# A change to a kernel

A Trainium2 kernel in raw Bass. Each change is traced through the code before it is run; then its result is given, and at the end why.

## The inputs

From the reference program:

~~~python
kernel_name = 'mk_decoder_postln_d1_seqx_r4_a7d312'
~~~

The reference program's inputs, by name, type and shape:

~~~text
x: float32 [16, 128, 256]
ctx_1024: float32 [16, 128, 256]
L0_attn_A: float32 [64, 64]
L0_attn_Bw: float32 [64, 256]
L0_attn_Bb: float32 [64]
L0_attn_Cw: float32 [256, 64]
L0_attn_Cb: float32 [256]
L0_attn_Dw: float32 [256, 256]
L0_attn_Db: float32 [256]
L0_attn_W_ih: float32 [384, 256]
L0_attn_b_ih: float32 [384]
L0_attn_W_hh: float32 [384, 128]
L0_attn_b_hh: float32 [384]
L0_attn_proj_w: float32 [256, 128]
L0_attn_proj_b: float32 [256]
L0_attn_gate_w: float32 [2, 256]
L0_attn_gate_b: float32 [2]
L0_xattn_Wq: float32 [256, 256]
L0_xattn_Wk: float32 [256, 256]
L0_xattn_Wv: float32 [256, 256]
L0_ffn_gate_w: float32 [256, 8]
L0_ffn_gate_b: float32 [8]
L0_ffn_w1: float32 [8, 256, 1024]
L0_ffn_b1: float32 [8, 1024]
L0_ffn_w2: float32 [8, 1024, 256]
L0_ffn_b2: float32 [8, 256]
~~~

## The kernel

This version passes the check below. Parts that the changes do not touch are left out, as marked.

~~~python
from contextlib import ExitStack
import concourse.bass as bass
from concourse import mybir
F32 = mybir.dt.float32
U32 = mybir.dt.uint32
F16 = mybir.dt.float16
BF16 = mybir.dt.bfloat16
ALU = mybir.AluOpType
ACT = mybir.ActivationFunctionType
AX = mybir.AxisListType
B, N, D = 16, 128, 256
SSM, RNN = 64, 128
FF, E = 1024, 8
S = B * N
CAP = int(1.25 * S / E)
CT = -(-CAP // 128)
P = 128
ST = P // B
TILES = S // P
# ... lines 20 to 25 stand in the diff
W_UP = 2.0 ** 11
TINY = 1e-24
PAIRS = ((0, 0), (1, 0), (0, 1))
# ... lines 29 to 31 left out
PIECES = ("k0", "k1", "k2", "k3", "k4", "k5", "v0", "v1", "k6", "v2", "k7", "v3", "v4", "v5", "v6", "v7")
# ... lines 33 to 39 left out
                  ("iota", E), ("tok", TILES)):
    CC[_name] = (_at, _at + _w)
    _at += _w
# ... lines 43 to 50 stand in the diff
        def sem(name):
            return ctx.enter_context(nc.semaphore(name))
        cst = sb("cst", [P, CW])
# ... lines 54 to 81 left out
        mhalf = sb("mhalf", [P, 4])
        epst = sb("epst", [P, 2])
# ... lines 84 to 89 left out
        h1 = sb("h1", [RNN, 2 * B], F16)
        h2 = sb("h2", [RNN, B], F16)
        nb = sb("nb", [RNN, 2 * B])
# ... lines 93 to 99 stand in the diff
            for d_ in dims:
                w *= d_
            ap = a[:, at:at + w]
            return ap if len(dims) == 1 else ap.rearrange("p (a b) -> p a b", a=dims[0])
        ctxb = view(arena[0], 0, HD, S)
        kT = view(arena[1], 0, HD, S)
        vt = view(arena[2], 0, B, D)
        ktm = view(arena3, 0, 4, 512)
# ... lines 108 to 138 left out
        x2 = sb("x2", [P, TILES, D])
        lg = sb("lg", [P, TILES, E])
        mx = sb("mx", [P, TILES])
        pe_ = sb("pe_", [P, TILES, E])
        top = sb("top", [P, TILES, 8])
# ... lines 144 to 153 left out
        slu = sb("slu", [P, 2, TILES], U32)
        lo = sb("lo", [P, 2, TILES], F16)
# ... lines 156 to 167 stand in the diff
        w2t = [view(wbuf, (2 * j + 1) * HD * FF, FK, D) for j in range(2)]
        wparts = [[arena[1][:, i * 2048:(i + 1) * 2048].bitcast(F16) for i in range(2)],
# ... lines 170 to 177 left out
        wscl = [sb(f"wscl{j}", [P, 2]) for j in range(2)]
        wprod = [sb(f"wprod{j}", [P, 1]) for j in range(2)]
# ... lines 180 to 204 stand in the diff
        FB = bank[4]
        QB = bank[5]
        TB = bank[6]
        SC = bank[7]
        NW = 2 * ST * B
        names = ("w_hh w_k w_v w_rec w_fin w_att w_late c_load ctx_load0 ctx_load1 ctx_load2 ctx_load3 xin0 xin1 xfin0 xfin1 xres0 xres1 "
                 "init_v init_p wsplit bsplit k_mm k_mul k_rot v_mm v_copy wsqs csqs nsum cguard nrm_done inv_done scl_done gcent "
                 "kv_hi kv_lo "
                 "in_done rz_ready ns_ready r_ready sg_ready npre_ready n_ready zh_ready h1_done hist_done h2_done hs_done "
# ... lines 214 to 221 stand in the diff
        def od(ap):
            return ap.rearrange("p (c two) -> p c two", two=2)[:, :, 1]
        def k_products(i):
            return ktm if i % 2 == 0 else x2[:].rearrange("p k d -> p (k d)")[:, 0:2048].rearrange("p (a b) -> p a b", a=4)
# ... lines 226 to 239 left out
        def _(sp):
            def load_in(k, j, first=False):
                if not first:
                    sp.wait_ge(q["in_done"], k - 1)
                sp.dma_start(xin_t[j][:], xT_d[:, :, bass.ts(k, P)]).then_inc(q[f"xin{j}"], 16)
            def load_fin(k, j, first=False):
                if not first:
                    sp.wait_ge(q["fuse_b"], k - 1)
                sp.dma_start(xfin_t[j][:], xT_d[:, :, bass.ts(k, P)]).then_inc(q[f"xfin{j}"], 16)
                sp.dma_start(xres[j][:], xtok[bass.ts(k, P), :]).then_inc(q[f"xres{j}"], 16)
# ... lines 250 to 258 left out
            for i in range(4):
                sp.dma_start(ctxb[:, :, bass.ts(i, 512)], ctxT_d[:, :, bass.ts(i, 512)]).then_inc(q[f"ctx_load{i}"], 16)
# ... lines 261 to 263 left out
                if i == 1:
# ... lines 265 to 268 left out
                    sp.dma_start(gb[:], gate_b.to_broadcast([P, 2])).then_inc(q["w_fin"], 16)
# ... lines 270 to 273 left out
            sp.dma_start(rgbt[:], rgb.to_broadcast([P, E])).then_inc(q["w_late"], 16)
# ... lines 275 to 277 left out
            for e in range(2):
                sp.dma_start(w1t[e], w1_d[:, e]).then_inc(q[f"w1l{e}"], 16)
# ... lines 280 to 286 stand in the diff
                load_in(2 * g + 3, 1)
                load_fin(2 * g + 3, 1)
            inputs(0)
            inputs(1)
# ... lines 291 to 298 stand in the diff
                    sp.wait_ge(q["w_lo"], 4 * e + 2)
# ... lines 300 to 316 stand in the diff
                pool.wait_ge(q["k_mul"], 4 * (i + 1))
                t = k_products(i)
                pool.tensor_tensor(kT[:, 0, bass.ts(i, 512)], t[:, 0, :], t[:, 1, :], ALU.subtract).then_inc(q["k_rot"], 1)
                pool.tensor_tensor(kT[:, 1, bass.ts(i, 512)], t[:, 2, :], t[:, 3, :], ALU.add).then_inc(q["k_rot"], 1)
            def rstd(var, eps, out_, ready, done, scratch, n):
                pool.wait_ge(var, n)
                pool.tensor_tensor(scratch[0], scratch[1], epst[:, 0:scratch[0].shape[-1]], ALU.add).then_inc(eps, 1)
                pool.wait_ge(eps, n)
                pool.tensor_tensor(out_, scratch[0], mhalf[:, 0:scratch[0].shape[-1]], ALU.pow).then_inc(done, 1)
# ... lines 326 to 331 left out
            def q_low(c):
                for h in range(HD):
                    pool.wait_ge(q["qh_ready"], 2 * c + h + 1)
                    pool.tensor_tensor(qp[1][:, h].rearrange("p b t -> p t b"), qr[:, h, :].rearrange("p (t b) -> p t b", b=B),
                                       qp[0][:, h].rearrange("p b t -> p t b"), ALU.subtract).then_inc(q["ql_ready"], 1)
            def ret_low(c):
                pool.wait_ge(q["rh_ready"], c + 1)
                pool.tensor_tensor(rp[1][:], ret[:], rp[0][:], ALU.subtract).then_inc(q["rl_ready"], 1)
            def rstd_2(c):
                rstd(q["var2"], q["eps2"], rs2[:], None, q["rstd2"], (ve2[:], mv2[:, :, 1]), c + 1)
            def iteration(g, A, M):
                if A:
                    rstd_1(2 * g - 2)
# ... lines 345 to 354 stand in the diff
                    rot_q(g - 1)
                if M:
                    rstd_2(g - 2)
                if A:
                    q_low(g - 1)
            pool.memset(ones[:], 1.0).then_inc(q["init_p"], 1)
            pool.memset(mhalf[:], -0.5).then_inc(q["init_p"], 1)
            pool.memset(epst[:], EPS).then_inc(q["init_p"], 1)
            pool.wait_ge(q["init_v"], INIT_V)
            pool.wait_ge(q["init_p"], INIT_P)
# ... lines 365 to 368 left out
            pool.tensor_tensor(inv[:], nrm[:], mhalf[:], ALU.pow).then_inc(q["inv_done"], 1)
# ... lines 370 to 377 left out
            rstd_2(CHUNKS - 1)
            for j in range(2):
                w = slice(j * TILES, (j + 1) * TILES)
                pool.wait_ge(q["hi1_ready"], j + 1)
                pool.tensor_tensor(hit[:, w, :], hi1[:, w, :], con("tok").unsqueeze(2).to_broadcast([P, TILES, E * CT]),
                                   ALU.mult).then_inc(q["hit_ready"], 1)
            def norms(e):
                pool.wait_ge(q["wnrm_ready"], 2 * e + 2)
# ... lines 386 to 391 stand in the diff
                    yield c, min(P, CAP - c * P), slice(e * CT + c, e * CT + c + 1)
# ... lines 393 to 439 stand in the diff
                t = CH * g + ST * j + s
                act.wait_ge(q["rz_ready"], t + 1)
# ... lines 442 to 445 left out
            def gates(n):
                act.wait_ge(q["fin_ready"], n + 1)
                for i in range(2):
                    nc.scalar.activation(gxs[:, i:i + 1], TB[:, i:i + 1], ACT.Sigmoid, bias=gb[:, i:i + 1]).then_inc(q["gx_ready"], 1)
# ... lines 450 to 536 left out
            def squares(e, j, i):
                for p in range(4):
# ... lines 539 to 543 left out
                    nc.scalar.activation(wjunk[p % 2].rearrange("p (a b) -> p a b", a=src.shape[1]), src, ACT.Square,
                                         accum_out=wsum2[j][:, p // 2, p % 2:p % 2 + 1]).then_inc(q["wsq_ready"], 1)
                act.wait_ge(q["wsq_ready"], 5 * e + 3)
                nc.scalar.activation(wjunk[0][:, 0:FK], b1t[:, bass.ds(e * FK, FK)], ACT.Square,
                                     accum_out=wsum2[j][:, 0, 2:3]).then_inc(q["wsq_ready"], 1)
            def w_high(e, j, p):
                if p == 0:
                    act.wait_ge(q["wscl_ready"], 4 * e + 1)
                nc.scalar.activation(quarter(w1p[j][0], w2p[j][0], p), quarter(w1t[j], w2t[j], p), ACT.Copy,
                                     scale=wscl[j][:, p // 2:p // 2 + 1]).then_inc(q["w_hi"], 1)
            def exponentials(part, a, b):
                act.wait_ge(q["rt"], RT_EXP[part])
                nc.scalar.activation(pe_[:, a:b, :], pe_[:, a:b, :], ACT.Exp).then_inc(q["ract"], 1)
# ... lines 557 to 564 left out
            def rows_high(e, j):
                act.wait_ge(q["xtr_ready"], e + 1)
                for h in range(HD):
                    nc.scalar.copy(xp[j][0][:, h, :], bank[h][:, 0:CAP]).then_inc(q["xhi_ready"], 1)
            def hidden(e, j, f):
                act.wait_ge(q["h_mm"], FK * e + f + 1)
                if f == 0:
                    act.wait_ge(q["wscl_ready"], 4 * e + 4)
                if f >= 4:
                    act.wait_ge(q["h_lo"], FK * e + f - 3)
                nc.scalar.activation(h32[:, f % 4, :], bank[2 + f % 4][:, 0:CAP], ACT.Relu,
                                     bias=b1s[j][:, f:f + 1]).then_inc(q["h32_ready"], 1)
            def expert(i, j):
# ... lines 578 to 585 left out
                if not last:
                    w_high(e + 1, 1 - j, 2)
# ... lines 588 to 593 stand in the diff
                                         bias=b2t[:, bass.ds(e * HD + h, 1)]).then_inc(q["yT_ready"], 1)
            for p in range(4):
                w_high(0, 0, p)
            rows_high(0, 0)
            with act.Fori(0, E // 2 - 1) as i:
                for j in range(2):
# ... lines 600 to 620 stand in the diff
                return nc.tensor.matmul(out_, lhsT, rhs, start=start, stop=stop, skip_group_check=True)
            def in_a(n, j):
                pe.wait_ge(q[f"xin{j}"], 16 * ((n - j) // 2 + 1) if isinstance(n, int) else 8 * n + (16 - 8 * j))
                mm(RZ[j][:, 0:NW], bzq[:, 0:RNN], bst[:, 0:NW], True, False)
                mm(NS[j][:, 0:NW], bzq[:, 0:RNN], bst[:, NW:2 * NW], True, False)
# ... lines 626 to 636 left out
            def rec(g, j, s):
                t = CH * g + ST * j + s
                pj, ps = prev(j, s)
# ... lines 640 to 655 left out
            def fin_a(n, j):
                pe.wait_ge(q[f"xfin{j}"], 16 * ((n - j) // 2 + 1) if isinstance(n, int) else 8 * n + (16 - 8 * j))
# ... lines 658 to 796 left out
            pe.wait_ge(q["init_v"], INIT_V)
            pe.wait_ge(q["init_p"], INIT_P)
# ... lines 799 to 828 left out
            pe.wait_ge(q["rt"], RT_CUM)
# ... lines 830 to 833 left out
            def norms(e, j, bk=1):
                pe.wait_ge(q["wsq_ready"], 5 * e + 5)
                mm(bank[bk][:, 384:390], ones[:], wsum2[j][:].rearrange("p w k -> p (w k)")).then_inc(q["wnsum"], 1)
            norms(0, 0, 6)
            ps = bank[1]
            for n in range(2 * TILES):
                if n % TILES == 0:
# ... lines 841 to 849 stand in the diff
                if free:
                    pe.wait_ge(q["yt_ready"], 2 * e - 4)
                if not (isinstance(e, int) and e == 0):
                    pe.wait_ge(q["wnrm_ready"], 2 * e + 1)
                for c in range(CT):
                    m = min(P, CAP - c * P)
                    for h in range(HD):
                        last = nc.tensor.transpose(bank[h][:, c * P:c * P + m], xe[j][0:m, c, h * P:(h + 1) * P], ident[0:m, 0:m])
                last.then_inc(q["xtr_ready"], 1)
            def hidden(e, j, f):
                if f >= 4:
                    pe.wait_ge(q["h32_ready"], FK * e + f - 3)
                if f % 4 == 0:
                    pe.wait_ge(q["w_lo"], 4 * e + f // 4 + 1)
# ... lines 864 to 867 left out
                last.then_inc(q["h_mm"], 1)
            def results_T(e):
                pe.wait_ge(q["yT_ready"], 2 * e + 2)
                for c in range(CT):
                    m = min(P, CAP - c * P)
                    for h in range(HD):
                        w = c * D + h * P
                        last = nc.tensor.transpose(bank[w // 512][0:m, w % 512:w % 512 + P], yT[:, h, c * P:c * P + m], ident)
                last.then_inc(q["ytr_ready"], 1)
            def expert(i, j, first=False, last_=False):
                e = 2 * i + j
                pe.wait_ge(q["xlo_ready"], 2 * e + 2)
                for f in range(FK):
                    hidden(e, j, f)
                    if f == 1 and not last_:
# ... lines 883 to 888 stand in the diff
                    pe.wait_ge(q["yT_ready"], 2 * e)
                for f in range(FK):
                    pe.wait_ge(q["h_lo"], FK * e + f + 1)
                    if f % 4 == 0:
                        pe.wait_ge(q["w_lo"], 4 * e + f // 4 + 3)
                    for h in range(HD):
# ... lines 895 to 905 stand in the diff
            rows_T(0, 0, 0, False)
            expert(0, 0, True)
# ... lines 908 to 913 left out
            pe.wait_ge(q["yt_ready"], 2 * E - 2)
            results_T(E - 1)
        @block.vector
        def _(dve):
            def rec(g, j, s):
                t = CH * g + ST * j + s
                pj, ps = prev(j, s)
                dve.wait_ge(q["ns_ready"], t + 1)
                dve.wait_ge(q["r_ready"], t + 1)
                nc.vector.tensor_tensor_scan(ub[:], rzb[:, 0:2 * B], NS[j][:, s * 32:s * 32 + 32], 0.0,
                                             ALU.mult, ALU.add).then_inc(q["npre_ready"], 1)
                nc.vector.tensor_scalar(ev(mb[:]), od(rzb[:, 2 * B:4 * B]), -1.0, 1.0, ALU.mult, ALU.add)
                nc.vector.tensor_tensor(od(mb[:]), od(rzb[:, 2 * B:4 * B]), h_of(pj, ps), ALU.mult).then_inc(q["zh_ready"], 1)
                dve.wait_ge(q["sg_ready"], t + 1)
                nc.vector.tensor_tensor(hsb[j][0:SSM, s * B:(s + 1) * B], RZ[j][0:SSM, NW + s * B:NW + (s + 1) * B], sgb[:],
                                        ALU.mult).then_inc(q["hs_done"], 1)
                dve.wait_ge(q["zh_ready"], t + 1)
                dve.wait_ge(q["n_ready"], t + 1)
                nc.vector.tensor_tensor_scan(h1[:], nb[:], mb[:], 0.0, ALU.mult, ALU.add).then_inc(q["h1_done"], 1)
                nc.vector.tensor_tensor_scan(hist[j][:, s * 32:(s + 1) * 32], nb[:], mb[:], 0.0, ALU.mult, ALU.add).then_inc(q["hist_done"], 1)
                dve.wait_ge(q["hist_done"], t + 1)
                nc.vector.tensor_tensor(h2[:], h_of(j, s), od(h1[:]), ALU.subtract).then_inc(q["h2_done"], 1)
            def fuse(n, j, part):
                if part == 0:
                    dve.wait_ge(q["gx_ready"], 2 * n + 2)
                    dve.wait_ge(q[f"xres{j}"], 16 * ((n - j) // 2 + 1) if isinstance(n, int) else 8 * n + (16 - 8 * j))
                    nc.vector.scalar_tensor_tensor(s1a[:], FB[:, 0:D], gxs[:, 0:1], xres[j][:], ALU.mult, ALU.add).then_inc(q["fuse_a"], 1)
                else:
                    dve.wait_ge(q["fuse_a"], n + 1)
                    nc.vector.scalar_tensor_tensor(s1b[:], FB[:, D:2 * D], gxs[:, 1:2], s1a[:], ALU.mult, ALU.add).then_inc(q["fuse_b"], 1)
            def stats_1(n):
                dve.wait_ge(q["fuse_b"], n + 1)
                nc.vector.bn_stats(st1[:], s1b[:]).then_inc(q["stat1"], 1)
                dve.wait_ge(q["init_v"], INIT_V)
# ... lines 948 to 1034 left out
            def low(n):
                i = int(PIECES[n][1:])
                dve.wait_ge(q["kv_hi"], n + 1)
                if PIECES[n][0] == "k":
                    w = bass.ts(i // 2, 512)
                    dst, src, first, k = kp[1][:, i % 2, w], kT[:, i % 2, w], kp[0][:, i % 2, w], 1
                else:
                    w = slice(2 * i, 2 * i + 2)
                    dst, src, first, k = vp[1][:, w, :], vt[:, w, :], vp[0][:, w, :], 2
# ... lines 1044 to 1093 left out
            nc.vector.memset(rzb[:], 0.0).then_inc(q["init_v"], 1)
            nc.vector.memset(nb[:], 0.0).then_inc(q["init_v"], 1)
            nc.vector.memset(hist[1][:], 0.0).then_inc(q["init_v"], 1)
            nc.vector.memset(hsb[1][0:SSM, :], 0.0).then_inc(q["init_v"], 1)
# ... lines 1098 to 1103 stand in the diff
            dve.wait_ge(q["w_hh"], 32)
            nc.vector.tensor_copy(bzp[:], bz[:]).then_inc(q["bsplit"], 1)
            nc.vector.tensor_copy(whp[0][:], whh[:]).then_inc(q["wsplit"], 1)
            dve.wait_ge(q["bsplit"], 1)
            nc.vector.tensor_tensor(bzr, bz[:], bzp[:], ALU.subtract).then_inc(q["bsplit"], 1)
            dve.wait_ge(q["wsplit"], 1)
            nc.vector.tensor_tensor(whr, whh[:], whp[0][:], ALU.subtract).then_inc(q["wsplit"], 1)
# ... lines 1111 to 1115 left out
            nc.vector.tensor_tensor(bzq[64:96, :], bzr[64:96, :], bzq[64:96, :], ALU.subtract).then_inc(q["bsplit"], 1)
# ... lines 1117 to 1119 left out
            nc.vector.tensor_tensor(whp[2][:], whr, whp[1][:], ALU.subtract).then_inc(q["wsplit"], 1)
            dve.wait_ge(q["init_p"], INIT_P)
# ... lines 1122 to 1138 left out
            def then(ins):
                step[0] += 1
                ins.then_inc(q["rt"], 1)
                dve.wait_ge(q["rt"], step[0])
            def soften(a, b, part):
# ... lines 1144 to 1151 left out
                then(nc.vector.tensor_reduce(mx[:, t], pe_[:, t, :], AX.X, ALU.add))
                then(nc.vector.reciprocal(mx[:, t], mx[:, t]))
                then(nc.vector.tensor_tensor(pe_[:, t, :], pe_[:, t, :], bk(mx[:, t]), ALU.mult))
            def choose(a, b):
                for k in range(a, b):
                    last = nc.vector.max(top[:, k, :], pe_[:, k, :])
                then(last)
# ... lines 1159 to 1164 stand in the diff
            q_low(c)
            residual(c - 1, 0)
            residual(c - 1, 1)
# ... lines 1168 to 1173 stand in the diff
                logits(c - 1, j)
                norm_2(c - 1, j)
# ... lines 1176 to 1184 left out
            for j in range(2):
                last = nc.vector.tensor_tensor(oh[j][:], topf[:, :, j].unsqueeze(1).to_broadcast([P, E, TILES]),
                                               con("iota").unsqueeze(2).to_broadcast([P, E, TILES]), ALU.is_equal)
            then(last)
            then(nc.vector.tensor_tensor(msk[:], oh[0][:], oh[1][:], ALU.add))
            then(nc.vector.tensor_tensor_scan(cum[:].rearrange("p e k -> p (e k)"), con("keep"), msk[:].rearrange("p e k -> p (e k)"),
                                              0.0, ALU.mult, ALU.add))
            nc.vector.tensor_tensor(pre[:], cum[:], msk[:], ALU.subtract)
            then(nc.vector.tensor_tensor(suf[:], cum[:, :, TILES - 1:TILES].to_broadcast([P, E, TILES]), cum[:], ALU.subtract))
# ... lines 1194 to 1199 stand in the diff
            then(nc.vector.tensor_tensor(rk[:], R, con("slot0").rearrange("p (e k) -> p e k", k=TILES), ALU.add))
            then(nc.vector.tensor_tensor(rk[:], rk[:], ov[:], ALU.add))
            for j in range(2):
                last = nc.vector.tensor_tensor(oh[j][:], oh[j][:], rk[:], ALU.mult)
            then(last)
            for j in range(2):
                last = nc.vector.tensor_reduce(slf[:, j, :], oh[j][:].rearrange("p e k -> p k e"), AX.X, ALU.add)
# ... lines 1207 to 1210 left out
            nc.vector.tensor_tensor(hi[:], slf[:], lo[:], ALU.subtract).then_inc(q["hi_ready"], 1)
            dve.wait_ge(q["hi_ready"], 1)
            for j in range(2):
                w = slice(j * TILES, (j + 1) * TILES)
                nc.vector.tensor_tensor(hi1[:, w, :], hi[:, j, :].unsqueeze(2).to_broadcast([P, TILES, E * CT]),
                                        iota16[:, P:].unsqueeze(1).to_broadcast([P, TILES, E * CT]), ALU.is_equal).then_inc(q["hi1_ready"], 1)
            flat_lo = lo[:].rearrange("p j k -> p (j k)")
            for n in range(0, 2 * TILES, 8):
                nc.vector.tensor_tensor(lo1[:, n:n + 8, :], flat_lo[:, n:n + 8].unsqueeze(2).to_broadcast([P, 8, P]),
                                        iota16[:, 0:P].unsqueeze(1).to_broadcast([P, 8, P]), ALU.is_equal).then_inc(q["ix_ready"], 1)
            def norms(e, j, bk=1):
                dve.wait_ge(q["wnsum"], e + 1)
                nc.vector.tensor_reduce(wtot[j][:], bank[bk][:, 384:390].rearrange("p (w k) -> p w k", w=2), AX.X, ALU.add).then_inc(q["wnrm_ready"], 1)
                dve.wait_ge(q["wnrm_ready"], 2 * e + 1)
                nc.vector.tensor_scalar(wnrm[j][:], wtot[j][:], TINY, None, ALU.max).then_inc(q["wnrm_ready"], 1)
            def scales(e, j):
                dve.wait_ge(q["winv_ready"], e + 1)
                nc.vector.tensor_scalar(wscl[j][:], winv[j][:], W_UP, None, ALU.mult).then_inc(q["wscl_ready"], 1)
                dve.wait_ge(q["wscl_ready"], 4 * e + 1)
                nc.vector.tensor_scalar(b1s[j][:], b1t[:, bass.ds(e * FK, FK)], wscl[j][:, 0:1], None, ALU.mult).then_inc(q["wscl_ready"], 1)
                nc.vector.tensor_tensor(wprod[j][:], wscl[j][:, 0:1], wscl[j][:, 1:2], ALU.mult).then_inc(q["wscl_ready"], 1)
                dve.wait_ge(q["wscl_ready"], 4 * e + 3)
                nc.vector.reciprocal(wund[j][:], wprod[j][:]).then_inc(q["wscl_ready"], 1)
            def w_low(e, j, p):
                dve.wait_ge(q["w_hi"], 4 * e + p + 1)
                nc.vector.scalar_tensor_tensor(quarter(w1p[j][1], w2p[j][1], p), quarter(w1t[j], w2t[j], p), wscl[j][:, p // 2:p // 2 + 1],
# ... lines 1237 to 1255 stand in the diff
                    nc.vector.tensor_tensor(xp[j][1][:, h, :], bank[h][:, 0:CAP], xp[j][0][:, h, :], ALU.subtract).then_inc(q["xlo_ready"], 1)
            def h_high(e, f):
                dve.wait_ge(q["h32_ready"], FK * e + f + 1)
                nc.vector.tensor_copy(hp[0][:, f, :], h32[:, f % 4, :]).then_inc(q["h_hi"], 1)
# ... lines 1260 to 1271 stand in the diff
                    h_high(e, f)
                    if f == 1 and not last:
                        norms(e + 1, 1 - j)
                    if f >= 1:
                        h_low(e, f - 1)
                    if f == 4 and not last:
# ... lines 1278 to 1290 stand in the diff
            rows_low(0, 0)
            w_low(0, 0, 3)
# ... lines 1293 to 1296 left out
            with dve.Fori(2, E // 2 - 1) as i:
                for j in range(2):
# ... lines 1299 to 1327 stand in the diff
    c = np.zeros((P, CW), f)
    def put(name, a):
# ... lines 1330 to 1336 left out
    scale = base[None, :].astype(np.float64) ** (pos[:, None] / 512.0)
# ... lines 1338 to 1408 left out
~~~

## The check

Each version is built for the chip and then run in the instruction-level simulator with its race detector on. The run must end, and the outputs must be finite and agree with the reference within bounds. A version can fail by a data race, a semaphore race, a deadlock, NaN or inf, wrong values, a read of memory that it has not written, or a refusal by the build. The simulator fills memory that was never written with NaN and refuses most reads of bytes that still belong to an earlier tile.

## Change 1, to the kernel above

~~~diff
--- before.py
+++ after.py
@@ -20,6 +20,7 @@
 CH = 2 * ST
 CHUNKS = N // CH
 HD = D // P
+DX = D + E
 FK = FF // P
 EPS = 1e-5
 Q_UP, K_UP, V_UP = 2.0 ** 7, 2.0 ** 12, 2.0 ** 12
@@ -43,8 +44,8 @@
 CW = _at
 def mk_decoder_kernel(nc, xtok, xT, ctxT, consts, AbE, BwT, CwE, DwT, W_ihT, b_rows, bsel, iota, W_hhT, projT,
                       gateT, gate_b, WqT, WkT, WvT, rgwT, rgb, w1, b1, w2, b2, out):
-    x2_d = nc.dram_tensor("x2_d", (S, D), F32, kind="Internal").ap()
-    ybuf = nc.dram_tensor("ybuf", (2 * S, D), F32, kind="Internal").ap()
+    x2_d = nc.dram_tensor("x2_d", (S, DX), F32, kind="Internal").ap()
+    acc_d = nc.dram_tensor("acc_d", (S, D), F32, kind="Internal").ap()
     with ExitStack() as ctx:
         def sb(name, shape, dt=F32):
             return ctx.enter_context(nc.sbuf_tensor(name, shape, dt))
@@ -93,7 +94,7 @@
         ub = sb("ub", [RNN, 2 * B])
         mb = sb("mb", [RNN, 2 * B])
         sgb = sb("sgb", [SSM, B])
-        arena = [sb(f"arena{i}", [P, 4096]) for i in range(3)]
+        arena = [sb(f"arena{i}", [P, 4096 + (64 if i == 2 else 0)]) for i in range(3)]
         arena3 = sb("arena3", [P, 2048])
         def view(a, at, *dims):
             w = 1
@@ -156,12 +157,13 @@
         hi = sb("hi", [P, 2, TILES], F16)
         v1 = sb("v1", [P, E * CT])
         v2 = sb("v2", [P, E * CT])
+        wte = sb("wte", [P, TILES, E])
+        yw = sb("yw", [P, E * CT])
         gix = sb("gix", [P, E * CT], U32)
         six = sb("six", [P, E * CT], U32)
         lo1 = vp[0][:].rearrange("p b d -> p (b d)").rearrange("p (n c) -> p n c", c=P)
         hi1, hit = (vp[1][:].rearrange("p b d -> p (b d)")[:, i * S:i * S + 2 * TILES * E * CT].rearrange("p (n c) -> p n c", c=E * CT)
                     for i in range(2))
-        wt = sb("wt", [P, 2, TILES])
         wsum = sb("wsum", [P, TILES])
         wbuf = sb("wbuf", [P, 4 * HD * FF])
         w1t = [view(wbuf, 2 * j * HD * FF, HD, FF) for j in range(2)]
@@ -180,25 +182,28 @@
         wund = [sb(f"wund{j}", [P, 1]) for j in range(2)]
         wjunk = [arena3[:, 1536:2048].bitcast(BF16), arena[0][:, 3584:4096].bitcast(BF16)]
         hp = [arena[0][:, i * FK * CAP // 2:(i + 1) * FK * CAP // 2].bitcast(F16).rearrange("p (f c) -> p f c", f=FK) for i in range(2)]
-        h32 = view(arena[2], 6 * D + 2 * HD * CAP, 4, CAP)
+        h32 = view(arena[2], 6 * DX + 2 * HD * CAP, 4, CAP)
         yT = view(arena[0], FK * CAP, HD, CAP)
         def quarter(a1, a2, p):
             return a1[:, :, p * FF // 2:(p + 1) * FF // 2] if p < 2 else a2[:, (p - 2) * FK // 2:(p - 1) * FK // 2, :]
-        yg = [view(wbuf, c * 4 * D, 4, D) for c in range(CHUNKS)]
-        ca = [view(arena[1], k * D, D) for k in range(4)]
-        cb = [view(arena[1], (4 + k) * D, D) for k in range(4)]
-        ot = [view(arena[1], (8 + 2 * r) * D, 2, D) for r in range(3)]
-        xe = [view(arena[2], j * 3 * D, 3, D) for j in range(2)]
-        xp = [[arena[2][:, 6 * D + (2 * j + i) * HD * CAP // 2:6 * D + (2 * j + i + 1) * HD * CAP // 2].bitcast(F16)
+        at = [view(wbuf, c * 2 * D, 2, D) for c in range(CHUNKS)]
+        xe = [view(arena[2], j * 3 * DX, 3, DX) for j in range(2)]
+        xp = [[arena[2][:, 6 * DX + (2 * j + i) * HD * CAP // 2:6 * DX + (2 * j + i + 1) * HD * CAP // 2].bitcast(F16)
                .rearrange("p (h c) -> p h c", h=HD) for i in range(2)] for j in range(2)]
         yt = [view(arena3, j * 3 * D, 3, D) for j in range(2)]
-        zero = sb("zero", [P, D])
-        st3 = sb("st3", [P, 2, 6])
+        zero = sb("zero", [P, 4])
+        st3 = sb("st3", [P, CHUNKS, 2, 6])
         mv3 = sb("mv3", [P, CHUNKS, 2, 2])
-        ve3 = sb("ve3", [P, 2])
+        ve3 = sb("ve3", [P, CHUNKS, 2])
         rs3 = sb("rs3", [P, CHUNKS, 2])
         ng3 = sb("ng3", [P, CHUNKS, 2])
         nm3 = sb("nm3", [P, CHUNKS, 2])
+        st4 = sb("st4", [P, CT, 6])
+        mv4 = sb("mv4", [P, CT, 2])
+        ve4 = sb("ve4", [P, CT])
+        rs4 = sb("rs4", [P, CT])
+        ng4 = sb("ng4", [P, CT])
+        nm4 = sb("nm4", [P, CT])
         bank = [ctx.enter_context(nc.psum_tensor(f"bank{i}", [P, 512], F32)) for i in range(8)]
         RZ = bank[0:2]
         NS = bank[2:4]
@@ -214,8 +219,8 @@
                  "fin_ready gx_ready fuse_a fuse_b stat1 var1 eps1 rstd1 x1_ready x1tr_ready x1T_ready x1R_ready "
                  "q_ready qmul_ready qr_ready qh_ready ql_ready sc_ready ret_ready rh_ready rl_ready pv_ready res_ready back_ready "
                  "stat2 var2 eps2 rstd2 lg_ready x2_ready rt ract rmm "
-                 "zrow x2_st hi_ready hi1_ready hit_ready ws_ready ix_ready imm imm_read gix_ready xe0 xe1 w1l0 w1l1 w2l0 w2l1 xtr_ready xhi_ready xlo_ready h_mm h32_ready h_hi h_lo y_mm wsq_ready wnsum wnrm_ready winv_ready wscl_ready w_hi w_lo yT_ready ytr_ready yt_ready yst0 yst1 "
-                 "yl0 yl1 yl2 yl3 yl4 yl5 yl6 yl7 c_w c_even c_odd c_b stat3 var3 eps3 neg3 pow3 rstd3 o_ready ost0 ost1 ost2")
+                 "x2_st acc_st wt_ready wt_st yw_ready yg0 yg1 hi_ready hi1_ready hit_ready ws_ready ix_ready imm imm_read gix_ready xe0 xe1 w1l0 w1l1 w2l0 w2l1 xtr_ready xhi_ready xlo_ready h_mm h32_ready h_hi h_lo y_mm wsq_ready wnsum wnrm_ready winv_ready wscl_ready w_hi w_lo yT_ready ytr_ready yt_ready yst0 yst1 "
+                 "yl0 yl1 yl2 yl3 yl4 yl5 yl6 yl7 stat3 var3 eps3 neg3 pow3 rstd3 o_ready ost fix_sum stat4 var4 eps4 neg4 pow4 rstd4 f_ready fst")
         q = {n: sem(n) for n in names.split()}
         def ev(ap):
             return ap.rearrange("p (c two) -> p c two", two=2)[:, :, 0]
@@ -280,7 +285,11 @@
                 sp.dma_start(w2t[e], w2_d[:, e]).then_inc(q[f"w2l{e}"], 16)
             def store_x2(c):
                 sp.wait_ge(q["x2_ready"], 2 * c + 3)
-                sp.dma_start(x2_d[bass.ds(2 * c * P, 2 * P), :].rearrange("(k p) d -> p k d", p=P), x2[:, bass.ds(2 * c, 2), :]).then_inc(q["x2_st"], 16)
+                sp.dma_start(x2_d[bass.ds(2 * c * P, 2 * P), 0:D].rearrange("(k p) d -> p k d", p=P), x2[:, bass.ds(2 * c, 2), :]).then_inc(q["x2_st"], 16)
+                sp.dma_start(acc_d[bass.ds(2 * c * P, 2 * P), :].rearrange("(k p) d -> p k d", p=P), x2[:, bass.ds(2 * c, 2), :]).then_inc(q["acc_st"], 16)
+            def store_wt(i, a, b):
+                sp.wait_ge(q["wt_ready"], i + 1)
+                sp.dma_start(x2_d[a * P:b * P, D:DX].rearrange("(k p) e -> p k e", p=P), wte[:, a:b, :]).then_inc(q["wt_st"], 16)
             def inputs(g):
                 load_in(2 * g + 2, 0)
                 load_fin(2 * g + 2, 0)
@@ -291,8 +300,11 @@
             with sp.Fori(2, CHUNKS - 1) as g:
                 inputs(g)
                 store_x2(g - 2)
-            for c in range(CHUNKS - 3, CHUNKS):
-                store_x2(c)
+            store_x2(CHUNKS - 3)
+            store_wt(0, 0, TILES - 4)
+            store_x2(CHUNKS - 2)
+            store_x2(CHUNKS - 1)
+            store_wt(1, TILES - 4, TILES)
             with sp.Fori(0, E // 2 - 1) as i:
                 for j in range(2):
                     e = 2 * i + j
@@ -300,17 +312,15 @@
                     sp.dma_start(w1t[j], w1_d[:, e + 2]).then_inc(q[f"w1l{j}"], 16)
                     sp.wait_ge(q["w_lo"], 4 * e + 4)
                     sp.dma_start(w2t[j], w2_d[:, e + 2]).then_inc(q[f"w2l{j}"], 16)
-            for j in range(2):
-                sp.wait_ge(q[f"yst{j}"], 16 * CT * (E // 2))
-            y_v = ybuf.rearrange("(j k p) d -> p j k d", j=2, p=P)
+            sp.wait_ge(q["yst0"], 16 * CT * (E // 2))
+            sp.wait_ge(q["yst1"], 16 * CT * (E // 2 - 1))
             for c in range(CHUNKS):
-                for j in range(2):
-                    sp.dma_start(yg[c][:, 2 * j:2 * j + 2, :], y_v[:, j, 2 * c:2 * c + 2, :]).then_inc(q[f"yl{c}"], 16)
+                sp.dma_start(at[c], acc_d[2 * c * P:2 * (c + 1) * P, :].rearrange("(k p) d -> p k d", p=P)).then_inc(q[f"yl{c}"], 16)
             for c in range(CHUNKS):
                 sp.wait_ge(q["o_ready"], c + 1)
-                sp.dma_start(out[2 * c * P:2 * (c + 1) * P, :].rearrange("(k p) d -> p k d", p=P), ot[c % 3]).then_inc(q[f"ost{c % 3}"], 16)
-            for r in range(3):
-                sp.wait_ge(q[f"ost{r}"], 16 * len(range(r, CHUNKS, 3)))
+                sp.dma_start(out[2 * c * P:2 * (c + 1) * P, :].rearrange("(k p) d -> p k d", p=P), at[c]).then_inc(q["ost"], 16)
+            sp.wait_ge(q["ost"], 16 * CHUNKS)
+            sp.wait_ge(q["fst"], 16 * CT)
         @block.gpsimd
         def _(pool):
             def rot_k(i):
@@ -345,10 +355,6 @@
                     if not M:
                         rot_k(3)
                     rstd_1(2 * g - 1)
-                if A and not M:
-                    for i in range(8):
-                        pool.dma_start(ybuf[i * 4 * P:(i + 1) * 4 * P, :].rearrange("(k p) d -> p k d", p=P),
-                                       zero[:].unsqueeze(1).to_broadcast([P, 4, D])).then_inc(q["zrow"], 16)
                 if M:
                     ret_low(g - 2)
                 if A:
@@ -386,6 +392,7 @@
                 pool.tensor_tensor(winv[e % 2][:], wnrm[e % 2][:], mhalf[:, 0:2], ALU.pow).then_inc(q["winv_ready"], 1)
             norms(0)
             pool.wait_ge(q["x2_st"], 16 * CHUNKS)
+            pool.wait_ge(q["wt_st"], 32)
             pool.wait_ge(q["gix_ready"], 1)
             def slots(e):
                 for c in range(CT):
@@ -393,47 +400,68 @@
             def gather(e):
                 if e >= 2:
                     pool.wait_ge(q["xtr_ready"], e - 1)
+                    pool.wait_ge(q["yw_ready"], 2 * (e - 1))
                 for c, m, col in slots(e):
                     pool.indirect_dma_start(
                         xe[e % 2][0:m, c, :], None, x2_d[:, :], bass.IndirectOffsetOnAxis(ap=gix[0:m, col], axis=0),
                         bounds_check=S - 1, oob_is_err=False).then_inc(q[f"xe{e % 2}"], 16)
+            def slot_weights(e):
+                pool.wait_ge(q[f"xe{e % 2}"], 16 * CT * (e // 2 + 1))
+                pool.tensor_copy(yw[:, e * CT:e * CT + 2], xe[e % 2][:, 0:2, D + e]).then_inc(q["yw_ready"], 1)
+                pool.tensor_copy(yw[0:CAP - 2 * P, e * CT + 2:e * CT + 3], xe[e % 2][0:CAP - 2 * P, 2, D + e:D + e + 1]).then_inc(q["yw_ready"], 1)
+            def gather_sums(e):
+                if e >= 1:
+                    pool.wait_ge(q[f"yst{(e - 1) % 2}"], 16 * CT * ((e - 1) // 2 + 1))
+                for c, m, col in slots(e):
+                    pool.indirect_dma_start(
+                        yt[e % 2][0:m, c, :], None, acc_d[:, :], bass.IndirectOffsetOnAxis(ap=gix[0:m, col], axis=0),
+                        bounds_check=S - 1, oob_is_err=False).then_inc(q[f"yg{e % 2}"], 16)
             def scatter(e):
                 pool.wait_ge(q["yt_ready"], 2 * e + 2)
                 for c, m, col in slots(e):
                     pool.indirect_dma_start(
-                        ybuf[:, :], bass.IndirectOffsetOnAxis(ap=six[0:m, col], axis=0), yt[e % 2][0:m, c, :], None,
-                        bounds_check=2 * S - 1, oob_is_err=False).then_inc(q[f"yst{e % 2}"], 16)
+                        acc_d[:, :], bass.IndirectOffsetOnAxis(ap=six[0:m, col], axis=0), yt[e % 2][0:m, c, :], None,
+                        bounds_check=S - 1, oob_is_err=False).then_inc(q[f"yst{e % 2}"], 16)
             gather(0)
             gather(1)
+            pool.wait_ge(q["acc_st"], 16 * CHUNKS)
             pool.wait_ge(q["gix_ready"], 2)
-            pool.wait_ge(q["zrow"], 16 * 8)
             for e in range(E):
+                slot_weights(e)
                 if e + 1 < E:
                     norms(e + 1)
                 if e + 2 < E:
                     gather(e + 2)
                 if e >= 1:
+                    gather_sums(e - 1)
                     scatter(e - 1)
-            scatter(E - 1)
-            def first_choice(c):
-                pool.wait_ge(q["c_w"], c + 1)
-                if c >= 2:
-                    pool.wait_ge(q["c_b"], 2 * c - 3)
-                pool.tensor_tensor(ca[2 * c % 4], yg[c][:, 0, :], x2[:, 2 * c, :], ALU.add).then_inc(q["c_even"], 1)
-            def rstd_3(c):
-                pool.wait_ge(q["var3"], c + 1)
-                pool.tensor_tensor(ng3[:, c, :], zero[:, 0:2], mv3[:, c, :, 0], ALU.subtract).then_inc(q["neg3"], 1)
-                pool.tensor_tensor(ve3[:], mv3[:, c, :, 1], epst[:, 0:2], ALU.add).then_inc(q["eps3"], 1)
-                pool.wait_ge(q["eps3"], c + 1)
-                pool.tensor_tensor(rs3[:, c, :], ve3[:], mhalf[:, 0:2], ALU.pow).then_inc(q["pow3"], 1)
-                pool.wait_ge(q["neg3"], c + 1)
-                pool.wait_ge(q["pow3"], c + 1)
-                pool.tensor_tensor(nm3[:, c, :], ng3[:, c, :], rs3[:, c, :], ALU.mult).then_inc(q["rstd3"], 1)
-            first_choice(0)
-            for c in range(CHUNKS):
-                if c + 1 < CHUNKS:
-                    first_choice(c + 1)
-                rstd_3(c)
+            gather_sums(E - 1)
+            def rstd_3(h):
+                n = slice(h * CHUNKS // 2, (h + 1) * CHUNKS // 2)
+                pool.wait_ge(q["var3"], (h + 1) * CHUNKS // 2)
+                pool.tensor_tensor(ng3[:, n, :], zero[:, 0:1].unsqueeze(2).to_broadcast([P, CHUNKS // 2, 2]), mv3[:, n, :, 0], ALU.subtract).then_inc(q["neg3"], 1)
+                pool.tensor_tensor(ve3[:, n, :], mv3[:, n, :, 1], epst[:, 0:1].unsqueeze(2).to_broadcast([P, CHUNKS // 2, 2]), ALU.add).then_inc(q["eps3"], 1)
+                pool.wait_ge(q["eps3"], h + 1)
+                pool.tensor_tensor(rs3[:, n, :], ve3[:, n, :], mhalf[:, 0:1].unsqueeze(2).to_broadcast([P, CHUNKS // 2, 2]), ALU.pow).then_inc(q["pow3"], 1)
+                pool.wait_ge(q["neg3"], h + 1)
+                pool.wait_ge(q["pow3"], h + 1)
+                pool.tensor_tensor(nm3[:, n, :], ng3[:, n, :], rs3[:, n, :], ALU.mult).then_inc(q["rstd3"], 1)
+            rstd_3(0)
+            rstd_3(1)
+            pool.wait_ge(q["var4"], 1)
+            pool.tensor_tensor(ng4[:], zero[:, 0:CT], mv4[:, :, 0], ALU.subtract).then_inc(q["neg4"], 1)
+            pool.tensor_tensor(ve4[:], mv4[:, :, 1], epst[:, 0:1].to_broadcast([P, CT]), ALU.add).then_inc(q["eps4"], 1)
+            pool.wait_ge(q["eps4"], 1)
+            pool.tensor_tensor(rs4[:], ve4[:], mhalf[:, 0:CT], ALU.pow).then_inc(q["pow4"], 1)
+            pool.wait_ge(q["neg4"], 1)
+            pool.wait_ge(q["pow4"], 1)
+            pool.tensor_tensor(nm4[:], ng4[:], rs4[:], ALU.mult).then_inc(q["rstd4"], 1)
+            pool.wait_ge(q["ost"], 16 * CHUNKS)
+            for c, m, col in slots(E - 1):
+                pool.wait_ge(q["f_ready"], c + 1)
+                pool.indirect_dma_start(
+                    out[:, :], bass.IndirectOffsetOnAxis(ap=six[0:m, col], axis=0), yt[(E - 1) % 2][0:m, c, :], None,
+                    bounds_check=S - 1, oob_is_err=False).then_inc(q["fst"], 16)
         @block.scalar
         def _(act):
             def rec(g, j, s):
@@ -588,6 +616,9 @@
                     w_high(e + 1, 1 - j, 3)
                 if not (isinstance(e, int) and e >= E - 2):
                     squares(e + 2, j, i + 1)
+                if not last:
+                    expert_out(e, j)
+            def expert_out(e, j):
                 act.wait_ge(q["y_mm"], e + 1)
                 for h in range(HD):
                     nc.scalar.activation(yT[:, h, :], bank[6 + h][:, 0:CAP], ACT.Identity, scale=wund[j][:],
@@ -600,21 +631,22 @@
                     expert(i, j)
             expert(E // 2 - 1, 0)
             expert(E // 2 - 1, 1)
-            def weighted(c):
-                act.wait_ge(q[f"yl{c}"], 32)
-                nc.scalar.activation(yg[c][:, 0, :], yg[c][:, 0, :], ACT.Copy, scale=wt[:, 0, 2 * c:2 * c + 1]).then_inc(q["c_w"], 1)
-            weighted(0)
-            weighted(1)
-            for c in range(CHUNKS):
-                if c + 2 < CHUNKS:
-                    weighted(c + 2)
-                act.wait_ge(q["rstd3"], c + 1)
-                if c >= 3:
-                    act.wait_ge(q[f"ost{c % 3}"], 16 * (c // 3))
+            def normalized(c):
+                act.wait_ge(q["rstd3"], 2 * c // CHUNKS + 1)
                 for i in range(2):
-                    last = nc.scalar.activation(ot[c % 3][:, i, :], cb[(2 * c + i) % 4], ACT.Identity,
+                    last = nc.scalar.activation(at[c][:, i, :], at[c][:, i, :], ACT.Identity,
                                                 bias=nm3[:, c, i:i + 1], scale=rs3[:, c, i:i + 1])
                 last.then_inc(q["o_ready"], 1)
+            for c in range(CHUNKS // 2):
+                normalized(c)
+            expert_out(E - 1, 1)
+            for c in range(CHUNKS // 2, CHUNKS):
+                normalized(c)
+            act.wait_ge(q["rstd4"], 1)
+            for c in range(CT):
+                m = min(P, CAP - c * P)
+                nc.scalar.activation(yt[1][0:m, c, :], yt[1][0:m, c, :], ACT.Identity,
+                                     bias=nm4[0:m, c:c + 1], scale=rs4[0:m, c:c + 1]).then_inc(q["f_ready"], 1)
         @block.tensor
         def _(pe):
             def mm(out_, lhsT, rhs, start=True, stop=True):
@@ -841,9 +873,7 @@
                     pe.wait_ge(q["hit_ready"], n // TILES + 1)
                 if n % 8 == 0:
                     pe.wait_ge(q["ix_ready"], n // 8 + 1)
-                mm(ps[:, 0:E * CT], lo1[:, n, :], hit[:, n, :], n == 0, False)
-                if n >= TILES:
-                    last = mm(ps[:, 64:64 + E * CT], lo1[:, n, :], hi1[:, n, :], False, n == 2 * TILES - 1)
+                last = mm(ps[:, 0:E * CT], lo1[:, n, :], hit[:, n, :], n == 0, n == 2 * TILES - 1)
             last.then_inc(q["imm"], 1)
             def rows_T(e, j, i, free=True):
                 pe.wait_ge(q[f"xe{j}"], 16 * CT * (i + 1))
@@ -883,6 +913,9 @@
                         if not (first or isinstance(e, int) and e < 2):
                             pe.wait_ge(q["yt_ready"], 2 * e - 2)
                         norms(e + 1, 1 - j)
+                    if f == 2 and last_:
+                        pe.wait_ge(q["yt_ready"], 2 * e - 2)
+                        results_T(e - 1)
                     if f == 4 and not last_:
                         rows_T(e + 1, 1 - j, i + j, not (first or isinstance(e, int) and e < 2))
                 if not first:
@@ -895,11 +928,8 @@
                         for n, (a, b) in enumerate(PAIRS):
                             last = mm(bank[6 + h][:, 0:CAP], w2p[j][a][:, f, h * P:(h + 1) * P], hp[b][:, f, :],
                                       f == n == 0, f == FK - 1 and n == 2)
-                    if f == 3 and not first:
-                        if not last_:
-                            pe.wait_ge(q["xlo_ready"], 2 * e + 4)
-                        else:
-                            pe.wait_ge(q["yt_ready"], 2 * e - 2)
+                    if f == 3 and not first and not last_:
+                        pe.wait_ge(q["xlo_ready"], 2 * e + 4)
                         results_T(e - 1)
                 last.then_inc(q["y_mm"], 1)
             pe.wait_ge(q["imm_read"], 1)
@@ -1098,6 +1128,7 @@
             for j in range(2):
                 nc.vector.memset(hsb[j][SSM:SSM + 2, :], 1.0).then_inc(q["init_v"], 1)
             nc.vector.memset(zero[:], 0.0).then_inc(q["init_v"], 1)
+            nc.vector.memset(mv4[:], 1.0).then_inc(q["init_v"], 1)
             for j in range(2):
                 nc.vector.memset(wsum2[j][:], 0.0).then_inc(q["init_v"], 1)
             nc.vector.memset(ones16[:], 1.0).then_inc(q["init_v"], 1)
@@ -1159,6 +1190,11 @@
                 for k in range(a, b):
                     last = nc.vector.max_index(topi[:, k, :], top[:, k, :], pe_[:, k, :])
                 then(last)
+            def weights(a, b):
+                t = slice(a, b)
+                then(nc.vector.tensor_tensor(wsum[:, t], top[:, t, 0], top[:, t, 1], ALU.add))
+                then(nc.vector.reciprocal(wsum[:, t], wsum[:, t]))
+                nc.vector.tensor_tensor(wte[:, t, :], pe_[:, t, :], wsum[:, t].unsqueeze(2).to_broadcast([P, b - a, E]), ALU.mult).then_inc(q["wt_ready"], 1)
             soften(0, TILES - 4, 0)
             rotate(c, 0)
             rotate(c, 1)
@@ -1168,6 +1204,7 @@
             choose(0, TILES - 4)
             decay(c, NS[0])
             ret_low(c)
+            weights(0, TILES - 4)
             stats_2(c - 1)
             var_2(c - 1)
             for j in range(2):
@@ -1194,6 +1231,7 @@
             assert step[0] == RT_CUM, step[0]
             norm_2(c, 0)
             norm_2(c, 1)
+            weights(TILES - 4, TILES)
             dve.wait_ge(q["rmm"], 1)
             R = bank[0][:, 0:E * TILES].rearrange("p (e k) -> p e k", k=TILES)
             nc.vector.tensor_scalar(ov[:], R, float(CAP), 4.0 * E * CT * P, ALU.is_gt, ALU.mult)
@@ -1237,19 +1275,11 @@
                                                quarter(w1p[j][0], w2p[j][0], p), ALU.mult, ALU.subtract).then_inc(q["w_lo"], 1)
             norms(0, 0, 6)
             dve.wait_ge(q["imm"], 1)
-            then(nc.vector.tensor_copy(v1[:], bank[1][:, 0:E * CT]))
-            nc.vector.tensor_copy(v2[:], bank[1][:, 64:64 + E * CT]).then_inc(q["imm_read"], 1)
+            nc.vector.tensor_copy(v1[:], bank[1][:, 0:E * CT]).then_inc(q["imm_read"], 1)
+            dve.wait_ge(q["imm_read"], 1)
             nc.vector.tensor_scalar(gix[:], v1[:], -1.0, 0.0, ALU.add, ALU.max).then_inc(q["gix_ready"], 1)
-            dve.wait_ge(q["imm_read"], 1)
-            then(nc.vector.scalar_tensor_tensor(v2[:], v2[:], float(S), v1[:], ALU.mult, ALU.add))
-            then(nc.vector.tensor_scalar(v1[:], v1[:], 0.0, 4.0 * S, ALU.is_equal, ALU.mult))
-            nc.vector.scalar_tensor_tensor(six[:], v2[:], -1.0, v1[:], ALU.add, ALU.add).then_inc(q["gix_ready"], 1)
-            nc.vector.tensor_tensor(wsum[:], top[:, :, 0], top[:, :, 1], ALU.add).then_inc(q["ws_ready"], 1)
-            dve.wait_ge(q["ws_ready"], 1)
-            nc.vector.reciprocal(wsum[:], wsum[:]).then_inc(q["ws_ready"], 1)
-            dve.wait_ge(q["ws_ready"], 2)
-            for j in range(2):
-                nc.vector.tensor_tensor(wt[:, j, :], top[:, :, j], wsum[:], ALU.mult)
+            then(nc.vector.tensor_scalar(v2[:], v1[:], 0.0, 4.0 * S, ALU.is_equal, ALU.mult))
+            nc.vector.scalar_tensor_tensor(six[:], v1[:], -1.0, v2[:], ALU.add, ALU.add).then_inc(q["gix_ready"], 1)
             def rows_low(e, j):
                 for h in range(HD):
                     dve.wait_ge(q["xhi_ready"], 2 * e + h + 1)
@@ -1260,12 +1290,17 @@
             def h_low(e, f):
                 dve.wait_ge(q["h_hi"], FK * e + f + 1)
                 nc.vector.tensor_tensor(hp[1][:, f, :], h32[:, f % 4, :], hp[0][:, f, :], ALU.subtract).then_inc(q["h_lo"], 1)
-            def results(e, j, stored):
+            def results(e, j, i):
                 dve.wait_ge(q["ytr_ready"], e + 1)
-                if stored is not None:
-                    dve.wait_ge(q[f"yst{j}"], stored)
-                nc.vector.tensor_copy(yt[j][:, 0:2, :], bank[0][:].rearrange("p (c d) -> p c d", c=2)).then_inc(q["yt_ready"], 1)
-                nc.vector.tensor_copy(yt[j][0:CAP - 2 * P, 2, :], bank[1][0:CAP - 2 * P, 0:D]).then_inc(q["yt_ready"], 1)
+                dve.wait_ge(q["yw_ready"], 2 * e + 2)
+                dve.wait_ge(q[f"yg{j}"], 16 * CT * (i + 1))
+                for c in range(CT):
+                    m = min(P, CAP - c * P)
+                    w = c * D
+                    last = nc.vector.scalar_tensor_tensor(yt[j][0:m, c, :], bank[w // 512][0:m, w % 512:w % 512 + D],
+                                                          yw[0:m, bass.ds(e * CT + c, 1)], yt[j][0:m, c, :], ALU.mult, ALU.add)
+                    if c >= 1:
+                        last.then_inc(q["yt_ready"], 1)
             def expert(i, j, last=False):
                 e = 2 * i + j
                 for f in range(FK):
@@ -1278,13 +1313,14 @@
                         scales(e + 1, 1 - j)
                     if f == 6 and not last:
                         rows_low(e + 1, 1 - j)
+                    if f == 4 and last:
+                        results(e - 1, 1 - j, i)
                 h_low(e, FK - 1)
                 for p in range(4):
                     if not last:
                         w_low(e + 1, 1 - j, p)
-                    if p == 3 and not (isinstance(e, int) and e == 0):
-                        pi = i if j else i - 1
-                        results(e - 1, 1 - j, None if isinstance(e, int) and e < 3 else 16 * CT * pi)
+                    if p == 3 and not last and not (isinstance(e, int) and e == 0):
+                        results(e - 1, 1 - j, i if j else i - 1)
             scales(0, 0)
             for p in range(3):
                 w_low(0, 0, p)
@@ -1299,29 +1335,29 @@
                     expert(i, j)
             expert(E // 2 - 1, 0)
             expert(E // 2 - 1, 1, True)
-            results(E - 1, 1, 16 * CT * (E // 2 - 1))
             for c in range(CHUNKS):
-                dve.wait_ge(q[f"yl{c}"], 32)
-                k = 2 * c + 1
-                nc.vector.scalar_tensor_tensor(ca[k % 4], yg[c][:, 1, :], wt[:, 0, k:k + 1], x2[:, k, :], ALU.mult, ALU.add).then_inc(q["c_odd"], 1)
+                dve.wait_ge(q[f"yl{c}"], 16)
                 for i in range(2):
-                    k = 2 * c + i
-                    dve.wait_ge(q["c_odd" if i else "c_even"], c + 1)
-                    if c >= 2:
-                        dve.wait_ge(q["o_ready"], c - 1)
-                    nc.vector.scalar_tensor_tensor(cb[k % 4], yg[c][:, 2 + i, :], wt[:, 1, k:k + 1], ca[k % 4], ALU.mult, ALU.add).then_inc(q["c_b"], 1)
-                for i in range(2):
-                    k = 2 * c + i
-                    dve.wait_ge(q["c_b"], k + 1)
-                    last = nc.vector.bn_stats(st3[:, i, :], cb[k % 4])
+                    last = nc.vector.bn_stats(st3[:, c, i, :], at[c][:, i, :])
                 last.then_inc(q["stat3"], 1)
                 dve.wait_ge(q["stat3"], c + 1)
                 for i in range(2):
-                    last = nc.vector.bn_aggr(mv3[:, c, i, :], st3[:, i, :])
+                    last = nc.vector.bn_aggr(mv3[:, c, i, :], st3[:, c, i, :])
                 last.then_inc(q["var3"], 1)
-INIT_V, INIT_P = 10, 3
-RT_EXP = (2, 9)
-RT_CUM = 19
+            results(E - 1, 1, E // 2 - 1)
+            dve.wait_ge(q["yt_ready"], 2 * E)
+            for c in range(CT):
+                m = min(P, CAP - c * P)
+                last = nc.vector.bn_stats(st4[0:m, c, :], yt[1][0:m, c, :])
+            last.then_inc(q["stat4"], 1)
+            dve.wait_ge(q["stat4"], 1)
+            for c in range(CT):
+                m = min(P, CAP - c * P)
+                last = nc.vector.bn_aggr(mv4[0:m, c, :], st4[0:m, c, :])
+            last.then_inc(q["var4"], 1)
+INIT_V, INIT_P = 11, 3
+RT_EXP = (2, 11)
+RT_CUM = 21
 def _constants():
     import numpy as np
     f = np.float32
~~~

### Trace

1. The hunks in order:
   - `DX = 264`; `x2_d` becomes [S, 264]; `ybuf` becomes `acc_d` [S, D].
   - `arena[2]` gains 64 columns.
   - `wte` and `yw` come in and `wt` goes. `h32`, `xe` and `xp` move to the DX pitch.
   - `at` replaces `yg/ca/cb/ot`. `zero` shrinks to [P,4], `st3/ve3` grow and the `*4` tiles arrive.
   - The semaphore names change.
   - SP: `store_x2` writes twice, `store_wt` is new, and the tail loads `acc_d`.
   - Pool: zero rows go; `slot_weights`, `gather_sums`, batched `rstd_3` and the final scatter to `out` arrive.
   - ACT: `expert_out` is split off and `normalized` works in place.
   - PE: one index product per n, and `results_T(6)` at f == 2 of the last expert.
   - DVE: `mv4` memset, `weights`, new `six`, new `results`, new tail; constants 11, (2, 11), 21.

2. Layout of `arena[2]`, in fp32 columns. With CAP = 320 and CT = 3, `xe` takes 2·3·264 = 1584. `xp` takes four blocks of 320, to 2864. `h32` takes 4·320, to 4144, and the tile has 4160. `yt` takes 2·768 = 1536 of `arena3`, ending where `wjunk[0]` starts. The small tiles net out below what `zero` and `wt` gave back, so space is no concern.

3. Constants. `init_v` gains one memset, so 10 becomes 11. Before the second exponential there were 2 + 3 + 2 + 2 = 9 steps on `rt`; `weights(0, TILES - 4)` adds two `then`s, giving 11. The assert sits before `weights(TILES - 4, TILES)`, so 19 becomes 21. All three agree.

4. Routing weights. `pe_` is normalised and `top` finished, both behind `then`, before `weights` reads them; `wsum` is also stepped. `wte = pe_ / (top0 + top1)` holds the right weight at the chosen expert's column. SP waits `wt_ready` 1 and 2 and writes columns D:DX, while Pool waits `x2_st` 128 and `wt_st` 32 before any gather. Every byte of `x2_d` is therefore written before the first row is fetched.

5. Slot index. `ps[:, 0:24]` now takes 32 products, start at n = 0, stop at n = 31, all in bank 1. An empty slot gives v1 = 0: `gix` = 0, `six` = -1 + 8192 = 8191, above `S - 1`, and is skipped. A full slot gives token in both. `imm_read` now reaches 1 at the copy, which both PE and DVE wait for. `v2` is finished by `then` before `six` reads it.

6. Does `gather(e + 2)` overwrite rows that `slot_weights(e)` is still reading? `gather` waits `yw_ready` 2(e-1) in its own numbering; for gather(2) that is 2, both copies of expert 0, and for gather(7) it is 12. It also waits `xtr_ready`. The copies wait `xe` at 48·(e//2+1). Row range 0:64 of c = 2 matches what was gathered and what `results` reads with m = 64. The overwrite is excluded.

7. Accumulation across experts. `gather_sums(e)` waits `yst` of e-1: e = 1 waits yst0 48, e = 4 waits yst1 96, e = 7 waits yst0 192. Each is that semaphore's full total so far. The DMA page of the Trainium skill says only the full count shows that data landed, and that DMAs on one queue are otherwise unordered; these waits meet that. The first gather follows `acc_st` 128. Reuse of `yt[e % 2]` is also safe, since gather_sums(e-1) waited for scatter(e-2). Each update is a plain gather, add and scatter with tokens unique within an expert.

8. `results(e-1, 1-j, i if j else i-1)`: for e = 2 (i = 1, j = 0) expert 1 waits yg1 48; for e = 5 expert 4 waits yg0 144; the last call for 6 passes i = 3 and waits yg0 192. `yw_ready` is 2e+2. Operands are PSUM times SBUF scalar plus SBUF, with only one tensor from PSUM, as the PSUM page requires. Increments come at c = 1 and 2, two per expert, so `yt_ready` keeps its old counts; c = 0 precedes them on the in-order Vector queue.

9. Can Pool and DVE block each other? Pool trip e: slot_weights(e), norms(e+1), gather(e+2), gather_sums(e-1), scatter(e-1). norms(e+1) needs DVE at f == 1 of expert e, preceded by PE's wait `yt_ready` 2e-2, which is results(e-2). That needs gather_sums(e-2), issued on trip e-1. rows_T(e+1) needs gather(e+1), also trip e-1. Each dependency points backwards. Trip 7 has no norms or gather.

10. The last expert on PE: before f = 0 it waits `xlo_ready` 16, so banks 0 and 1 are read out by ACT and DVE. At f == 2 it waits `yt_ready` 12 (results(5) done), and results_T waits `yT_ready` 14. ACT gives that in `expert_out(6)` after y_mm 7, before its own hidden(7). DVE at f == 4 then finds `ytr_ready` 7. The norms for expert 7 in bank 1 were read before its scales, hence before its `w_lo`. No cycle and no bank overlap result.

11. The tail. `at` spans columns 0:4096 of `wbuf`, exactly w1t[0] and w2t[0], the fp32 weights of expert 6. SP waits yst0 192, reached only after results(6), long after those weights were split. Expert 7's weights lie at 4096 and above. With yst1 144, the loaded sums include experts 0 to 6. In-place `normalized(c)` waits rstd3 1 for c < 4, otherwise 2; those follow var3 4 and 8, so bn_stats has read.

12. Does holding `expert_out(7)` behind four `normalized` calls hang? They need var3 4, which needs only `yl0..3`, after scatter(6); DVE finished results(6) earlier. Next ACT waits y_mm 8, PE transposes after `yt_ready` 14, DVE does results(7) with yg1 192. `yT` is rewritten only after y_mm 8, which follows results_T(6) on PE. It proceeds.

13. Final rows. DVE waits `yt_ready` 16 before bn_stats. `mv4` was preset to 1.0, so rows 64:128 of c = 2 are defined for Pool. The broadcasts have shapes [P,4,2] and [P,3], matching their outputs. ACT rewrites `yt[1]` after `rstd4`; Pool waits `ost` 128 and `f_ready` c+1 before scattering into `out`, so these rows land after the plain ones. SP waits fst 48.

14. Weighing. The riskiest new access is the gather of `acc_d` against the previous expert's scatter, closed by `pool.wait_ge(q[f"yst{(e - 1) % 2}"], ...)`; next is the double write of `out`, closed by `ost` 128. Left-out lines may hold another use of `zero` or `arena[2]`. The forecast is that the version passes.

Verdict before the run: it passes the check (chance of passing: 86 in 100).

### Result

The version passed the check. It also gave the right result on a Trainium2 chip.

## Why change 1 passed

A near version failed with a data race:

~~~text
PsumBankConflict: PSUM bank conflict (core 0): PE WRITE(bank0) and the earlier DVE READ(bank0) both use PSUM bank 0, partitions 0-31, and nothing orders them: the earlier instruction is DVE instruction #1486 and engine PE is only synchronized with DVE instructions through #1481.
[cut]
~~~

From that version to this one:

~~~diff
--- before.py
+++ after.py
@@ -915,5 +915,5 @@
                         norms(e + 1, 1 - j)
                     if f == 2 and last_:
-                        pe.wait_ge(q["yT_ready"], 2 * e)
+                        pe.wait_ge(q["yt_ready"], 2 * e - 2)
                         results_T(e - 1)
                     if f == 4 and not last_:
~~~

The place most easily broken is bank 0 in the last expert, e = 7. There `results_T(6)` now runs at f == 2, and its transposes write bank 0 for c = 0 and 1 and bank 1 for c = 2. DVE's `results(5)` reads those same banks, and DVE issues it only after `w_low` for expert 7.

`pe.wait_ge(q["yt_ready"], 2 * e - 2)` asks for 12. Since `results` increments twice per expert, 12 is met only when `results(5)` has finished its reads.

The near version waited for `yT_ready` 14 instead. That is ACT's count, and `results_T(6)` already waits for `2 * e + 2` = 14, so the line added no order against DVE. The message says so: PE writes bank 0, the earlier DVE read is #1486, and PE is synchronized only through #1481. The read is likely `results(5)`. PE's latest DVE wait by f == 2 is `w_lo` 29, the first `w_low` of expert 7, which precedes that read. `xlo_ready` 16 covers `rows_low(7)`, which is earlier still.

The PSUM page gives the rule: two engines on one bank and quadrant must be kept apart by a semaphore. It also says a collision gives an error and wrong data on the chip. The near version on a chip is not run. The kernel before the change waited for the same `yt_ready` count, at f == 3.

The trace in hindsight. The forecast was right. Step 10 decided it: `yt_ready` 12 means `results(5)` is done before PE writes banks 0 and 1. Its earlier clause, that `xlo_ready` 16 means banks 0 and 1 are read out, holds only for expert 7's rows: PE writes `results_T(5)` there after that same count, and `results(5)` reads it later. Step 14 ranked the `acc_d` gather as riskiest, while the near failure lay in bank 0.

Step 2 is false: "The small tiles net out below what `zero` and `wt` gave back". The small tiles add 286 columns and 284 are returned, so they add 2; with the 64 of `arena[2]` growth is 66 columns, 264 bytes.

Step 3's count of nine rests partly on left-out lines of `soften`, and step 5's token value on the unprinted `tok` constant. The passing run settles both for this version, along with step 14's doubt about left-out uses of `zero` and `arena[2]`.

To carry over. When a transpose into a shared PSUM bank is moved earlier, check that its wait counts the engine that last reads that bank, here DVE's `yt_ready`, and not only the engine that produces the transpose's input, here ACT's `yT_ready`.
